# A change to a kernel

A Trainium2 kernel in Tile for eight cores. Each change is traced through the code before it is run; then its result is given, and at the end why.

## The inputs

From the reference program:

~~~python
kernel_name = 'mk_seq_preln_d1_jaxref_r8_dd3721'
_drawn_inputs = setup_float32
def setup_float32(seed: int=0):
    np.random.seed(seed)
    _w = jnp.asarray
    def _L0_attn_setup():
        import jax, jax.numpy as jnp
        import numpy as np
        B, L, D_IN, D_OUT, H, WIN = (1, 256, 128, 128, 16, 64)
        D_H = D_OUT // H
        key = jax.random.key(0)
        ks = jax.random.split(key, 5)
        s = 0.02
        return {'x': jax.random.normal(ks[0], (B, L, D_IN), dtype=jnp.float32), 'Wq': jax.random.normal(ks[1], (D_IN, D_OUT), dtype=jnp.float32) * s, 'Wk': jax.random.normal(ks[2], (D_IN, D_OUT), dtype=jnp.float32) * s, 'Wv': jax.random.normal(ks[3], (D_IN, D_OUT), dtype=jnp.float32) * s, 'Wo': jax.random.normal(ks[4], (D_OUT, D_IN), dtype=jnp.float32) * s}
    _L0_attn_in = _L0_attn_setup()
    def _L0_ffn_setup():
        import jax, jax.numpy as jnp
        import numpy as np
        TOP_K = 2
        CAPACITY_FACTOR = 1.0
        key = jax.random.key(0)
        ks = jax.random.split(key, 4)
        sl, bs, hs, ffn, E = (256, 8, 128, 512, 8)
        x = jax.random.normal(ks[0], (sl, bs, hs), dtype=jnp.float32)
        w_router = jax.random.normal(ks[1], (hs, E), dtype=jnp.float32) * 0.02
        w1 = jax.random.normal(ks[2], (E, hs, ffn), dtype=jnp.float32) * 0.02
        w2 = jax.random.normal(ks[3], (E, ffn, hs), dtype=jnp.float32) * 0.02
        bias = jnp.zeros((1, 1, hs), dtype=jnp.float32)
        return {'x': x, 'w_router': w_router, 'w1': w1, 'w2': w2, 'bias': bias}
    _L0_ffn_in = _L0_ffn_setup()
    _d = {'L0_attn_x': _L0_attn_in['x'], 'L0_attn_Wq': _L0_attn_in['Wq'], 'L0_attn_Wk': _L0_attn_in['Wk'], 'L0_attn_Wv': _L0_attn_in['Wv'], 'L0_attn_Wo': _L0_attn_in['Wo'], 'L0_ffn_w_router': _L0_ffn_in['w_router'], 'L0_ffn_w1': _L0_ffn_in['w1'], 'L0_ffn_w2': _L0_ffn_in['w2'], 'L0_ffn_bias': _L0_ffn_in['bias']}
    _x0 = _d['L0_attn_x']
    _d['L0_attn_x'] = jax.random.normal(jax.random.fold_in(jax.random.key(0), 1), (8, 1024, 128), dtype=_x0.dtype)
    del _x0
    return _d
def setup_float32(seed=0):
    import zlib
    import numpy as np
    out = dict(_drawn_inputs(seed))
    spreads = {'L0_ffn_bias': (0.0, 0.1)}
    factors = {'L0_attn_Wq': 8.0,
     'L0_attn_Wk': 8.0,
     'L0_attn_Wv': 8.0,
     'L0_attn_Wo': 7.971,
     'L0_ffn_w_router': 5.303,
     'L0_ffn_w1': 4.756,
     'L0_ffn_w2': 4.689}
    for name, (base, spread) in spreads.items():
        noise = np.random.default_rng([zlib.crc32(name.encode()), seed]).standard_normal(out[name].shape)
        drawn = base * np.exp(spread * noise) if base else spread * noise
        out[name] = jnp.asarray(drawn.astype(out[name].dtype))
    for name, factor in factors.items():
        out[name] = (out[name] * factor).astype(out[name].dtype)
    return out
def setup_inputs():
    return {k: jnp.asarray(v).astype(jnp.bfloat16) for k, v in setup_float32(0).items()}
~~~

## The kernel

This version passes the check below.

~~~python
import ml_dtypes
import numpy as np
import concourse.bass as bass
from concourse import mybir
F32 = mybir.dt.float32
BF16 = mybir.dt.bfloat16
F16 = mybir.dt.float16
ALU = mybir.AluOpType
AF = mybir.ActivationFunctionType
AX = mybir.AxisListType
CORES = ("core_a", "core_b", "hbm")
SSCALE = 2.0**-16
def input_shard_spec():
    return {"L0_attn_x": (CORES, None, None)}
def _consts():
    p = np.arange(128)
    s = p // 32
    i = p % 32
    ident = np.eye(128)
    selT = (i[:, None] == i[None, :]).astype(np.float32)
    c = np.arange(96)
    age = c[None, :] - i[:, None]
    tri = np.where((age >= 0) & (age < 64), 0.0, -30000.0)
    tri4 = np.tile(tri, (1, 4))
    hm = np.repeat(((p // 8) % 4)[:, None] == np.arange(4)[None, :], 32, axis=1)
    vm = np.repeat(s[:, None] == np.arange(4)[None, :], 8, axis=1)
    ca = np.concatenate([ident, selT, tri4, hm, vm], 1).astype(np.float16)
    iota = np.tile((1000 + np.tile(np.arange(64), 8))[None, :], (128, 1))
    lstrict = (p[:, None] < p[None, :]).astype(np.float32)
    cb = np.concatenate([lstrict, iota], 1).astype(np.float16)
    tb = np.tile(-1e-6 * np.arange(8), (128, 2))
    cf = tb.astype(np.float32)
    sones = (((np.arange(32) // 8)[None, :] == s[:, None]) * SSCALE).astype(ml_dtypes.bfloat16)
    lt = np.repeat((np.arange(8)[None, :] < np.arange(8)[:, None]), 8, axis=1)
    return ca, cb, cf, sones, lt.astype(np.float32)
def kernel(tc, ins, outs):
    nc = tc.nc
    x, out = ins["L0_attn_x"], outs[0]
    pid = nc.sync.partition_id()
    ca_d, cb_d, cf_d, so_d, lt_d = [nc.inline_tensor(a, name=f"cst{k}") for k, a in enumerate(_consts())]
    Q = range(4)
    with (
        tc.tile_pool(name="w", bufs=1) as wp,
        tc.tile_pool(name="act", bufs=1) as ap,
        tc.tile_pool(name="tmp", bufs=2) as tp,
        tc.tile_pool(name="psb", bufs=2, space=bass.MemoryType.PSUM) as pb,
        tc.tile_pool(name="psa", bufs=2, space=bass.MemoryType.PSUM) as pa,
        tc.tile_pool(name="pss", bufs=2, space=bass.MemoryType.PSUM) as pss,
    ):
        big = lambda: pb.tile([128, 2, 512], F32, name="big")
        accb = lambda: pa.tile([128, 512], F32, name="accb")
        sm = lambda: pss.tile([128, 512], F32, name="sm")
        sm16 = lambda: pss.tile([128, 1024], F16, name="sm16", tag="sm")
        xv = x[0].rearrange("(q p c) d -> p q c d", q=4, c=2)
        xs = [ap.tile([128, 2, 128], BF16, name=f"xs{q}") for q in Q]
        ca = wp.tile([128, 800], F16, name="ca")
        cf = wp.tile([128, 16], F32, name="cf")
        cb = wp.tile([128, 640], F16, name="cb")
        sones = wp.tile([128, 32], BF16, name="sones")
        wqkv = [wp.tile([128, 128], BF16, name=f"wqkv{k}") for k in range(4)]
        wr = wp.tile([128, 8], BF16, name="wr")
        bias = wp.tile([128, 128], BF16, name="bias")
        lt = wp.tile([128, 64], F32, name="lt")
        w1 = wp.tile([128, 8, 512], BF16, name="w1")
        w2 = wp.tile([128, 8, 4, 128], BF16, name="w2")
        nc.sync.dma_start(out=xs[0][:], in_=xv[:, 0])
        nc.scalar.dma_start(out=ca[:, 0:128], in_=ca_d[:, 0:128])
        nc.sync.dma_start(out=xs[1][:], in_=xv[:, 1])
        nc.scalar.dma_start(out=wqkv[0][:], in_=ins["L0_attn_Wq"][:, :])
        nc.sync.dma_start(out=wqkv[1][:], in_=ins["L0_attn_Wk"][:, :])
        nc.scalar.preload_act_table_set("natural_log_exp_and_others")
        nc.sync.dma_start(out=wqkv[2][:], in_=ins["L0_attn_Wv"][:, :])
        nc.sync.dma_start(out=ca[:, 128:800], in_=ca_d[:, 128:800])
        nc.sync.dma_start(out=xs[2][:], in_=xv[:, 2])
        nc.sync.dma_start(out=xs[3][:], in_=xv[:, 3])
        nc.sync.dma_start(out=sones[:], in_=so_d[:, :])
        nc.sync.dma_start(out=wqkv[3][:], in_=ins["L0_attn_Wo"][:, :])
        nc.sync.dma_start(out=wr[:], in_=ins["L0_ffn_w_router"][:, :])
        nc.sync.dma_start(out=cf[:], in_=cf_d[:, :])
        nc.sync.dma_start(out=cb[:], in_=cb_d[:, :])
        nc.sync.dma_start(out=bias[:], in_=ins["L0_ffn_bias"][0].broadcast_to([128, 128]))
        nc.sync.dma_start(out=lt[:], in_=lt_d[bass.ds(pid, 1), :].broadcast_to([128, 64]))
        for e2 in range(2):
            es = slice(4 * e2, 4 * e2 + 4)
            nc.sync.dma_start(out=w1[:, es], in_=ins["L0_ffn_w1"][es].rearrange("e h f -> h e f"))
        for e2 in range(2):
            es = slice(4 * e2, 4 * e2 + 4)
            nc.sync.dma_start(out=w2[:, es], in_=ins["L0_ffn_w2"][es].rearrange("e (f c) h -> f e c h", c=4))
        ident, selT, tri4 = ca[:, 0:128], ca[:, 128:256], ca[:, 256:640]
        hm = ca[:, 640:768].rearrange("p (s i) -> p s i", s=4)
        vm = ca[:, 768:800].rearrange("p (s d) -> p s d", s=4)
        lstrict, iota = cb[:, 0:128], cb[:, 128:640]
        ones = wp.tile([128, 128], F16, name="ones")
        mhalf = wp.tile([128, 2], F32, name="mhalf")
        nc.gpsimd.memset(mhalf[:], -0.5)
        eps = wp.tile([128, 1], F32, name="eps")
        nc.vector.memset(eps[:], 1e-5)
        nc.vector.memset(ones[:], 1.0)
        def bn(src):
            st = tp.tile([128, 2, 6], F32, name="st", bufs=4)
            mv = tp.tile([128, 2, 2], F32, name="mv", bufs=8)
            for c in range(2):
                nc.vector.bn_stats(out=st[:, c], in_=src[:, c])
            for c in range(2):
                nc.vector.bn_aggr(out=mv[:, c], in_=st[:, c])
            return mv
        def rstd_act(mv):
            r = tp.tile([128, 2], F32, name="rstd", bufs=8)
            nc.scalar.activation(r[:], mv[:, :, 1], AF.Ln, bias=eps[:])
            nc.scalar.activation(r[:], r[:], AF.Exp, scale=-0.5)
            return r
        def rstd_pool(mv):
            r = tp.tile([128, 2], F32, name="rstd", bufs=8)
            nc.gpsimd.tensor_scalar(out=r[:], in0=mv[:, :, 1], scalar1=1e-5, scalar2=None, op0=ALU.add)
            nc.gpsimd.tensor_tensor(out=r[:], in0=r[:], in1=mhalf[:], op=ALU.pow)
            return r
        def normalize(src, dst, mv, r):
            for c in range(2):
                nc.vector.tensor_scalar(
                    out=dst[:, c], in0=src[:, c], scalar1=mv[:, c, 0:1], scalar2=r[:, c : c + 1],
                    op0=ALU.subtract, op1=ALU.mult,
                )
        qT = [ap.tile([128, 320], F16, name=f"qT{q}") for q in Q]
        kx = [ap.tile([128, 8, 4, 32], F16, name=f"kx{q}") for q in Q]
        vx = [ap.tile([128, 8, 4, 4, 8], F16, name=f"vx{q}") for q in Q]
        kT = [ap.tile([128, 256], F16, name=f"kT{q}") for q in Q]
        vc = [ap.tile([128, 8, 4, 8], F16, name=f"vc{q}") for q in Q]
        xnT = [ap.tile([128, 256], F16, name=f"xnT{q}") for q in Q]
        nc.gpsimd.memset(qT[3][:, 256:320], 0.0)
        S = {}
        def h_bn(q):
            S["mv", q] = bn(xs[q])
            S["r", q] = rstd_act(S["mv", q])
        def h_norm(q):
            xn = tp.tile([128, 2, 128], F16, name="xn", bufs=3)
            normalize(xs[q], xn, S["mv", q], S["r", q])
            ps = sm16()
            for c in range(2):
                nc.tensor.transpose(ps[:, c * 128 : (c + 1) * 128], xn[:, c], ident)
            S["hps", q] = ps
        def h_qk(q):
            nc.vector.tensor_copy(
                out=xnT[q][:].rearrange("p (t c) -> p c t", c=2),
                in_=S["hps", q][:, 0:256].rearrange("p (c t) -> p c t", c=2),
            )
            ps = sm()
            nc.tensor.matmul(ps[:, 0:256], wqkv[0][:], xnT[q][:], start=True, stop=True)
            nc.tensor.matmul(ps[:, 256:512], wqkv[1][:], xnT[q][:], start=True, stop=True)
            nc.scalar.copy(kT[q][:], ps[:, 256:512])
            nc.scalar.copy(qT[q][:, 0:256], ps[:, 0:256])
            if q:
                nc.gpsimd.tensor_copy(out=qT[q - 1][:, 256:320], in_=qT[q][:, 0:64])
        def h_kx(q):
            nc.vector.tensor_tensor(
                out=kx[q][:],
                in0=kT[q][:].rearrange("p (b i) -> p b i", i=32).unsqueeze(2).broadcast_to([128, 8, 4, 32]),
                in1=hm.unsqueeze(1).broadcast_to([128, 8, 4, 32]), op=ALU.mult,
            )
        def h_v(q):
            ps = sm()
            for b in range(8):
                for s in range(4):
                    nc.tensor.matmul(
                        ps[32 * s : 32 * s + 32, 32 * b : 32 * b + 32], xnT[q][:, 32 * b : 32 * b + 32],
                        wqkv[2][:].rearrange("p (g s d) -> p g s d", g=4, s=4)[:, :, s], start=True, stop=True,
                    )
            nc.scalar.copy(vc[q][:].rearrange("p b g d -> p (b g d)"), ps[:, 0:256])
        def h_vx(q):
            sh = [128, 32, 4, 8]
            nc.vector.tensor_tensor(
                out=vx[q][:].rearrange("p b g s d -> p (b g) s d"),
                in0=vc[q][:].rearrange("p b g d -> p (b g) d").unsqueeze(2).broadcast_to(sh),
                in1=vm.unsqueeze(1).broadcast_to(sh), op=ALU.mult,
            )
        acc = [None] * 4
        first = [0] * 4
        tri2 = tri4.rearrange("p (j k c) -> p j k c", j=4, k=3)[:, :, 0:3:2]
        quads = [slice(32 * g, 32 * g + 32) for g in range(4)]
        def sc(G):
            q, u = divmod(G, 2)
            ps = [big(), big()]
            for g in range(4):
                nc.tensor.matmul(
                    ps[g // 2][:, g % 2, 0:384].rearrange("p (j k c) -> p j k c", j=4, k=3)[:, :, 0:3:2],
                    selT[quads[g]], tri2[quads[g]], start=True, stop=False, skip_group_check=True,
                )
            for j in range(4):
                b = 4 * u + j
                for g in range(4):
                    nc.tensor.matmul(
                        ps[g // 2][:, g % 2, j * 96 : (j + 1) * 96], kx[q][quads[g], b].rearrange("p s i -> p (s i)"),
                        qT[q][quads[g], b * 32 : b * 32 + 96], start=False, stop=True, skip_group_check=True,
                    )
            Ps = []
            for gp in range(2):
                P = tp.tile([128, 2, 384], BF16, name="P", bufs=6)
                nc.scalar.activation(P[:], ps[gp][:, :, 0:384], AF.Exp, scale=8.0**-0.5)
                Ps.append(P)
            S["P", G] = Ps
        def pv(G):
            q, u = divmod(G, 2)
            Ps = S["P", G]
            if G == 0:
                acc[0] = accb()
            if u == 1 and q < 3:
                acc[q + 1] = accb()
            for j in range(4):
                b = 4 * u + j
                gb = 8 * q + b
                for qq in (q, q + 1):
                    lo, hi = max(32 * gb, 256 * qq), min(32 * gb + 96, 256 * qq + 256)
                    if lo >= hi or qq > 3:
                        continue
                    for k in range(2):
                        for g in range(4):
                            lhsT = vx[q][:, b, g].rearrange("p s d -> p (s d)") if k == 0 else sones[:]
                            oo = k * 256 - 256 * qq
                            nc.tensor.matmul(
                                acc[qq][quads[g], lo + oo : hi + oo], lhsT,
                                Ps[g // 2][:, g % 2, j * 96 + lo - 32 * gb : j * 96 + hi - 32 * gb],
                                start=(first[qq] < 4), stop=False, skip_group_check=True,
                            )
                            first[qq] += 1
        x2 = [ap.tile([128, 2, 128], F32, name=f"x2{q}") for q in Q]
        xf = [ap.tile([128, 2, 128], F16, name=f"xf{q}") for q in Q]
        sel = ap.tile([128, 4, 2, 8], F16, name="sel")
        lg = ap.tile([128, 4, 2, 8], F32, name="lg")
        m8 = ap.tile([128, 4, 2, 8], F32, name="m8")
        OH = [ap.tile([128, 2, 8, 64], F16, name=f"OH{q}") for q in Q]
        def p_ctx(q):
            ls = tp.tile([128, 256], F32, name="ls")
            nc.scalar.activation(ls[:], acc[q][:, 256:512], AF.Ln)
            nc.scalar.activation(ls[:], ls[:], AF.Exp, scale=-1.0)
            ctx = ap.tile([128, 256], F16, name=f"ctx{q}")
            nc.vector.scalar_tensor_tensor(
                out=ctx[:], in0=acc[q][:, 0:256], scalar=SSCALE, in1=ls[:], op0=ALU.mult, op1=ALU.mult
            )
            S["ctx", q] = ctx
        def p_res(q):
            ps = sm()
            S["pps", q] = ps
            for c in range(2):
                nc.tensor.matmul(
                    ps[:, c * 128 : c * 128 + 128], S["ctx", q][:].rearrange("p (t c) -> p c t", c=2)[:, c], wqkv[3][:],
                    start=True, stop=True,
                )
            nc.vector.tensor_tensor(
                out=x2[q][:], in0=ps[:, 0:256].rearrange("p (c d) -> p c d", c=2), in1=xs[q][:], op=ALU.add
            )
            S["mv2", q] = bn(x2[q])
            S["r2", q] = rstd_pool(S["mv2", q])
        def p_norm(q):
            normalize(x2[q], xf[q], S["mv2", q], S["r2", q])
            nc.gpsimd.tensor_tensor(
                out=x2[q][:], in0=x2[q][:], in1=bias[:].unsqueeze(1).broadcast_to([128, 2, 128]), op=ALU.add
            )
            xt_ps = S["pps", q][:, 256:384].bitcast(F16)
            for c in range(2):
                nc.tensor.transpose(xt_ps[:, c * 128 : (c + 1) * 128], xf[q][:, c], ident)
        def p_rt(q):
            ps = S["pps", q]
            xfT = tp.tile([128, 256], F16, name="xfT")
            nc.vector.tensor_copy(out=xfT[:], in_=ps[:, 256:384].bitcast(F16))
            for c in range(2):
                nc.tensor.matmul(
                    ps[:, 384 + c * 8 : 392 + c * 8], xfT[:, c * 128 : (c + 1) * 128], wr[:], start=True, stop=True
                )
            nc.vector.tensor_tensor(
                out=lg[:, q], in0=ps[:, 384:400].rearrange("p (c e) -> p c e", c=2),
                in1=cf[:].rearrange("p (c e) -> p c e", c=2), op=ALU.add,
            )
            for c in range(2):
                nc.vector.max(out=m8[:, q, c], in_=lg[:, q, c])
            nc.vector.tensor_tensor(
                out=sel[:, q], in0=lg[:, q], in1=m8[:, q, :, 1:2].broadcast_to([128, 2, 8]), op=ALU.is_ge
            )
            nc.tensor.matmul(
                ps[:, 448:464], lstrict, sel[:, q].rearrange("p c e -> p (c e)"), start=True, stop=True
            )
        def p_qv(q):
            ps = S["pps", q]
            qv = tp.tile([128, 2, 8], F16, name="qv", bufs=4)
            S["qv", q] = qv
            nc.vector.scalar_tensor_tensor(
                out=qv[:], in0=sel[:, q], scalar=1000.0, in1=ps[:, 448:464].rearrange("p (c e) -> p c e", c=2),
                op0=ALU.mult, op1=ALU.add,
            )
        def p_oh(q):
            qv = S["qv", q]
            nc.vector.tensor_tensor(
                out=OH[q][:], in0=qv[:].unsqueeze(3).broadcast_to([128, 2, 8, 64]),
                in1=iota.rearrange("p (e j) -> p e j", e=8).unsqueeze(1).broadcast_to([128, 2, 8, 64]), op=ALU.is_equal,
            )
        W16 = ap.tile([128, 4, 2, 8], F16, name="W16")
        ct = ap.tile([128, 8], F32, name="ct")
        cts = ap.tile([128, 8, 8], F32, name="cts")
        rks = ap.tile([128, 64], F32, name="rks")
        ex = ap.tile([128, 8, 8], F32, name="rex")
        def r_send(cc, recv):
            sh = [128, 4, 2, 8]
            cps = sm()
            nc.tensor.matmul(cps[:, 0:64], ones[:], sel[:].rearrange("p q c e -> p (q c e)"), start=True, stop=True)
            nc.vector.tensor_reduce(
                out=ct[:], in_=cps[:, 0:64].rearrange("p (a e) -> p e a", e=8), axis=AX.X, op=ALU.add
            )
            S["inc"] = cc.remote_dma_broadcast_einops(cts[:], ct[:], remote_sem=recv, repeat="R p f -> S p R f")
            rps = sm()
            rv = rps[:, 0:64].rearrange("p (q c e) -> p q c e", q=4, c=2)
            for c in range(2):
                nc.tensor.matmul(
                    rv, lstrict, sel[:, :, c : c + 1].broadcast_to(sh), start=(c == 0), stop=False, skip_group_check=True
                )
            nc.tensor.matmul(rv[:, :, 1], ident, sel[:, :, 0], start=False, stop=False, skip_group_check=True)
            for q in range(3):
                for c in range(2):
                    nc.tensor.matmul(
                        rps[:, 16 * (q + 1) : 64], ones[:],
                        sel[:, q, c : c + 1].broadcast_to([128, 2 * (3 - q), 8]),
                        start=False, stop=False, skip_group_check=True,
                    )
            nc.vector.tensor_copy(out=rks[:], in_=rps[:, 0:64])
        def r_soft():
            l3 = lg[:].rearrange("p q c e -> p (q c) e")
            m3 = m8[:].rearrange("p q c e -> p (q c) e")
            d = tp.tile([128, 8, 8], F32, name="rd")
            nc.vector.tensor_tensor(out=d[:], in0=l3, in1=m3[:, :, 0:1].broadcast_to([128, 8, 8]), op=ALU.subtract)
            t = tp.tile([128, 8, 8], F32, name="rt")
            tanh = nc.scalar.activation(t[:], d[:], AF.Tanh, scale=0.5)
            nc.vector.tensor_scalar(out=d[:], in0=t[:], scalar1=-1.0, scalar2=1.0, op0=ALU.mult, op1=ALU.add)
            nc.vector.reciprocal(out=d[:], in_=d[:])
            nc.vector.scalar_tensor_tensor(out=ex[:], in0=t[:], scalar=1.0, in1=d[:], op0=ALU.add, op1=ALU.mult)
            se = tp.tile([128, 8], F32, name="se")
            nc.vector.tensor_reduce(out=se[:], in_=ex[:], axis=AX.X, op=ALU.add)
            nc.vector.reciprocal(out=se[:], in_=se[:])
            s3 = sel[:].rearrange("p q c e -> p (q c) e")
            nc.vector.tensor_tensor(out=ex[:], in0=ex[:], in1=se[:].unsqueeze(2).broadcast_to([128, 8, 8]), op=ALU.mult)
            nc.vector.tensor_tensor(out=ex[:], in0=ex[:], in1=s3, op=ALU.mult)
        def r_valid(cc, recv):
            cc.wait_inc(recv, S["inc"], acquire=[cts[:]])
            cm = tp.tile([128, 8, 8], F32, name="cm")
            nc.vector.tensor_tensor(out=cm[:], in0=cts[:], in1=lt[:].rearrange("p (a b) -> p a b", a=8), op=ALU.mult)
            base = tp.tile([128, 8], F32, name="base")
            nc.vector.tensor_reduce(out=base[:], in_=cm[:].rearrange("p r e -> p e r"), axis=AX.X, op=ALU.add)
            rk = tp.tile([128, 8, 8], F32, name="rk")
            nc.vector.tensor_tensor(
                out=rk[:], in0=rks[:].rearrange("p (a e) -> p a e", e=8),
                in1=base[:].unsqueeze(1).broadcast_to([128, 8, 8]), op=ALU.add,
            )
            nc.vector.scalar_tensor_tensor(
                out=W16[:].rearrange("p q c e -> p (q c) e"), in0=rk[:], scalar=2047.5, in1=ex[:],
                op0=ALU.is_lt, op1=ALU.mult,
            )
        mine = [ap.tile([128, 256], BF16, name=f"mine{q}") for q in Q]
        every = [ap.tile([128, 8, 256], BF16, name=f"every{q}") for q in Q]
        def f_gather(q):
            xg = tp.tile([128, 8, 2, 64], F16, name="xg")
            S["xg", q] = xg
            ps = big()
            for c in range(2):
                nc.tensor.matmul(
                    ps[:, c], xf[q][:, c], OH[q][:, c].rearrange("p e j -> p (e j)"), start=True, stop=True
                )
            nc.scalar.copy(xg[:].rearrange("p e c j -> p c e j"), ps[:].rearrange("p c (e j) -> p c e j", e=8))
        def f_up(q, e2):
            ps = big()
            for ee in range(2):
                e = 2 * e2 + ee
                for f in range(4):
                    nc.tensor.matmul(
                        ps[:, ee, f * 128 : f * 128 + 128], w1[:, e].rearrange("p (f c) -> p c f", c=4)[:, f],
                        S["xg", q][:, e].rearrange("p c j -> p (c j)"), start=True, stop=True,
                    )
            h = tp.tile([128, 2, 4, 128], BF16, name="hT", bufs=10)
            nc.scalar.activation(h[:].rearrange("p a f s -> p a (f s)"), ps[:], AF.Gelu_apprx_tanh)
            S["h", q, e2] = h
        def f_oht(q):
            tps = sm16()
            for e in range(8):
                for c in range(2):
                    nc.tensor.transpose(tps[64 * c : 64 * c + 64, 128 * e : 128 * e + 128], OH[q][:, c, e], ident)
            OHT = tp.tile([128, 8, 128], F16, name="OHT")
            nc.vector.tensor_copy(out=OHT[:].rearrange("p e t -> p (e t)"), in_=tps[:])
            S["OHT", q] = OHT
            S["ys", q] = tp.tile([128, 8, 128], F16, name="ys")
        def f_ws(q):
            ps = sm()
            for e in range(8):
                for c in range(2):
                    nc.tensor.matmul(
                        ps[64 * c : 64 * c + 64, e : e + 1], OH[q][:, c, e], W16[:, q, c, e : e + 1],
                        start=True, stop=True,
                    )
            ws = tp.tile([128, 8], F32, name="ws")
            nc.vector.tensor_copy(out=ws[:], in_=ps[:, 0:8])
            S["ws", q] = ws
        def f_down(q, e2):
            if e2 % 2 == 0:
                S["y", q] = accb()
            yv = S["y", q][:].rearrange("p (e d) -> p e d", e=4)
            for ee in range(2):
                e = 2 * e2 + ee
                for f in range(4):
                    nc.tensor.matmul(
                        yv[:, e % 4], S["h", q, e2][:, ee, f], w2[:, e, f], start=(f == 0), stop=(f == 3)
                    )
        def f_ys(q, e4):
            yv = S["y", q][:].rearrange("p (e d) -> p e d", e=4)
            nc.vector.tensor_tensor(
                out=S["ys", q][:, 4 * e4 : 4 * e4 + 4], in0=yv,
                in1=S["ws", q][:, 4 * e4 : 4 * e4 + 4].unsqueeze(2).broadcast_to([128, 4, 128]), op=ALU.mult,
            )
        def f_comb(q):
            ops = big()
            for e in range(8):
                for c in range(2):
                    nc.tensor.matmul(
                        ops[:, c, 0:128], S["OHT", q][64 * c : 64 * c + 64, e], S["ys", q][64 * c : 64 * c + 64, e],
                        start=(e == 0), stop=(e == 7),
                    )
            nc.vector.tensor_tensor(
                out=mine[q][:].rearrange("p (c d) -> p c d", c=2), in0=ops[:, :, 0:128], in1=x2[q][:], op=ALU.add
            )
        def ship(q, cc, sem):
            inc = cc.remote_dma_broadcast_einops(every[q][:], mine[q][:], remote_sem=sem, repeat="R p f -> S p R f")
            cc.wait_inc(sem, inc, acquire=[every[q][:]])
            nc.sync.dma_start(
                out=out[:, 256 * q : 256 * q + 256, :].rearrange("r (p c) d -> p r (c d)", c=2), in_=every[q][:]
            )
        ET = mybir.EngineType
        with tc.collective(
            replica_groups=[list(range(8))], shared_outs=[cts[:]] + [e[:] for e in every], sems=5
        ) as cc, tc.manual_schedule(engines={ET.PE, ET.Activation, ET.DVE}):
            h_bn(0)
            h_bn(1)
            h_norm(0)
            h_qk(0)
            h_norm(1)
            h_kx(0)
            h_v(0)
            h_qk(1)
            sc(0)
            h_vx(0)
            h_kx(1)
            h_v(1)
            h_bn(2)
            h_bn(3)
            h_norm(2)
            sc(1)
            pv(0)
            h_vx(1)
            h_qk(2)
            sc(2)
            pv(1)
            h_kx(2)
            h_v(2)
            h_norm(3)
            p_ctx(0)
            sc(3)
            pv(2)
            h_vx(2)
            h_qk(3)
            p_res(0)
            sc(4)
            pv(3)
            h_kx(3)
            h_v(3)
            p_ctx(1)
            p_norm(0)
            sc(5)
            pv(4)
            h_vx(3)
            p_rt(0)
            p_res(1)
            sc(6)
            pv(5)
            p_ctx(2)
            p_qv(0)
            p_oh(0)
            p_norm(1)
            sc(7)
            pv(6)
            p_res(2)
            p_rt(1)
            f_gather(0)
            pv(7)
            p_ctx(3)
            nc.scalar.preload_act_table_set("gelu_apprx_tanh_and_others")
            p_qv(1)
            p_oh(1)
            p_norm(2)
            p_res(3)
            f_up(0, 0)
            p_rt(2)
            f_up(0, 1)
            p_norm(3)
            p_qv(2)
            f_up(0, 2)
            p_rt(3)
            p_qv(3)
            r_send(cc, cc.sems[0])
            f_up(0, 3)
            f_gather(1)
            r_soft()
            f_oht(0)
            p_oh(2)
            p_oh(3)
            for e2 in range(4):
                f_up(1, e2)
                if e2 == 1:
                    f_down(0, 0)
                    f_down(0, 1)
            f_gather(2)
            r_valid(cc, cc.sems[0])
            for q in Q:
                f_ws(q)
                f_ys(q, 0)
                if q < 2:
                    f_up(q + 2, 0)
                f_down(q, 2)
                if q < 2:
                    f_up(q + 2, 1)
                f_down(q, 3)
                f_ys(q, 1)
                if q < 3:
                    f_oht(q + 1)
                if q < 2:
                    f_up(q + 2, 2)
                if q < 3:
                    f_down(q + 1, 0)
                if q < 2:
                    f_up(q + 2, 3)
                f_comb(q)
                if q < 3:
                    f_down(q + 1, 1)
                if q == 0:
                    f_gather(3)
                ship(q, cc, cc.sems[1 + q])
~~~

## The check

Each version is built for the chip and then run in the instruction-level simulator with its race detector on. The run must end, and the outputs must be finite and agree with the reference within bounds. A version can fail by a data race, a semaphore race, a deadlock, NaN or inf, wrong values, a read of memory that it has not written, or a refusal by the build. The simulator fills memory that was never written with NaN and refuses most reads of bytes that still belong to an earlier tile. Tile gives a tile its slot at its first write; tiles of one tag take their slots in the order in which the code first writes them, while other ready work may be reordered; a deadlock over slots is found when the kernel is built.

## Change 1, to the kernel above

~~~diff
--- before.py
+++ after.py
@@ -128,24 +128,36 @@
         xnT = [ap.tile([128, 256], F16, name=f"xnT{q}") for q in Q]
         nc.gpsimd.memset(qT[3][:, 256:320], 0.0)
         S = {}
+        zr = wp.tile([128, 512], F16, name="zr")
+        nc.vector.memset(zr[:], 0.0)
+        wu = big()
+        for k in range(9):
+            nc.tensor.matmul(wu[:, 0], zr[:, 0:128], zr[:], start=True, stop=True)
         def h_bn(q):
             S["mv", q] = bn(xs[q])
+        def h_rs(q):
             S["r", q] = rstd_act(S["mv", q])
         def h_norm(q):
             xn = tp.tile([128, 2, 128], F16, name="xn", bufs=3)
             normalize(xs[q], xn, S["mv", q], S["r", q])
+            S["xn", q] = xn
+        def h_T(q):
             ps = sm16()
             for c in range(2):
-                nc.tensor.transpose(ps[:, c * 128 : (c + 1) * 128], xn[:, c], ident)
+                nc.tensor.transpose(ps[:, c * 128 : (c + 1) * 128], S["xn", q][:, c], ident)
             S["hps", q] = ps
-        def h_qk(q):
+        def h_xt(q):
             nc.vector.tensor_copy(
                 out=xnT[q][:].rearrange("p (t c) -> p c t", c=2),
                 in_=S["hps", q][:, 0:256].rearrange("p (c t) -> p c t", c=2),
             )
+        def h_qk(q):
             ps = sm()
+            S["qk", q] = ps
             nc.tensor.matmul(ps[:, 0:256], wqkv[0][:], xnT[q][:], start=True, stop=True)
             nc.tensor.matmul(ps[:, 256:512], wqkv[1][:], xnT[q][:], start=True, stop=True)
+        def h_cp(q):
+            ps = S["qk", q]
             nc.scalar.copy(kT[q][:], ps[:, 256:512])
             nc.scalar.copy(qT[q][:, 0:256], ps[:, 0:256])
             if q:
@@ -164,7 +176,13 @@
                         ps[32 * s : 32 * s + 32, 32 * b : 32 * b + 32], xnT[q][:, 32 * b : 32 * b + 32],
                         wqkv[2][:].rearrange("p (g s d) -> p g s d", g=4, s=4)[:, :, s], start=True, stop=True,
                     )
-            nc.scalar.copy(vc[q][:].rearrange("p b g d -> p (b g d)"), ps[:, 0:256])
+            S["v", q] = ps
+        def h_vc(q, dve=False):
+            ps = S["v", q]
+            if dve:
+                nc.vector.tensor_copy(out=vc[q][:].rearrange("p b g d -> p (b g d)"), in_=ps[:, 0:256])
+            else:
+                nc.scalar.copy(vc[q][:].rearrange("p b g d -> p (b g d)"), ps[:, 0:256])
         def h_vx(q):
             sh = [128, 32, 4, 8]
             nc.vector.tensor_tensor(
@@ -191,6 +209,9 @@
                         ps[g // 2][:, g % 2, j * 96 : (j + 1) * 96], kx[q][quads[g], b].rearrange("p s i -> p (s i)"),
                         qT[q][quads[g], b * 32 : b * 32 + 96], start=False, stop=True, skip_group_check=True,
                     )
+            S["sc", G] = ps
+        def ex_(G):
+            ps = S["sc", G]
             Ps = []
             for gp in range(2):
                 P = tp.tile([128, 2, 384], BF16, name="P", bufs=6)
@@ -227,16 +248,19 @@
         lg = ap.tile([128, 4, 2, 8], F32, name="lg")
         m8 = ap.tile([128, 4, 2, 8], F32, name="m8")
         OH = [ap.tile([128, 2, 8, 64], F16, name=f"OH{q}") for q in Q]
-        def p_ctx(q):
+        def p_ls(q):
             ls = tp.tile([128, 256], F32, name="ls")
+            S["ls", q] = ls
             nc.scalar.activation(ls[:], acc[q][:, 256:512], AF.Ln)
             nc.scalar.activation(ls[:], ls[:], AF.Exp, scale=-1.0)
+        def p_ctx(q):
+            ls = S["ls", q]
             ctx = ap.tile([128, 256], F16, name=f"ctx{q}")
             nc.vector.scalar_tensor_tensor(
                 out=ctx[:], in0=acc[q][:, 0:256], scalar=SSCALE, in1=ls[:], op0=ALU.mult, op1=ALU.mult
             )
             S["ctx", q] = ctx
-        def p_res(q):
+        def p_wo(q):
             ps = sm()
             S["pps", q] = ps
             for c in range(2):
@@ -244,6 +268,8 @@
                     ps[:, c * 128 : c * 128 + 128], S["ctx", q][:].rearrange("p (t c) -> p c t", c=2)[:, c], wqkv[3][:],
                     start=True, stop=True,
                 )
+        def p_res(q):
+            ps = S["pps", q]
             nc.vector.tensor_tensor(
                 out=x2[q][:], in0=ps[:, 0:256].rearrange("p (c d) -> p c d", c=2), in1=xs[q][:], op=ALU.add
             )
@@ -254,17 +280,24 @@
             nc.gpsimd.tensor_tensor(
                 out=x2[q][:], in0=x2[q][:], in1=bias[:].unsqueeze(1).broadcast_to([128, 2, 128]), op=ALU.add
             )
+        def p_T(q):
             xt_ps = S["pps", q][:, 256:384].bitcast(F16)
             for c in range(2):
                 nc.tensor.transpose(xt_ps[:, c * 128 : (c + 1) * 128], xf[q][:, c], ident)
-        def p_rt(q):
+        def p_xf(q):
             ps = S["pps", q]
             xfT = tp.tile([128, 256], F16, name="xfT")
+            S["xfT", q] = xfT
             nc.vector.tensor_copy(out=xfT[:], in_=ps[:, 256:384].bitcast(F16))
+        def p_lg(q):
+            ps = S["pps", q]
+            xfT = S["xfT", q]
             for c in range(2):
                 nc.tensor.matmul(
                     ps[:, 384 + c * 8 : 392 + c * 8], xfT[:, c * 128 : (c + 1) * 128], wr[:], start=True, stop=True
                 )
+        def p_rt(q):
+            ps = S["pps", q]
             nc.vector.tensor_tensor(
                 out=lg[:, q], in0=ps[:, 384:400].rearrange("p (c e) -> p c e", c=2),
                 in1=cf[:].rearrange("p (c e) -> p c e", c=2), op=ALU.add,
@@ -274,6 +307,8 @@
             nc.vector.tensor_tensor(
                 out=sel[:, q], in0=lg[:, q], in1=m8[:, q, :, 1:2].broadcast_to([128, 2, 8]), op=ALU.is_ge
             )
+        def p_rk(q):
+            ps = S["pps", q]
             nc.tensor.matmul(
                 ps[:, 448:464], lstrict, sel[:, q].rearrange("p c e -> p (c e)"), start=True, stop=True
             )
@@ -285,9 +320,9 @@
                 out=qv[:], in0=sel[:, q], scalar=1000.0, in1=ps[:, 448:464].rearrange("p (c e) -> p c e", c=2),
                 op0=ALU.mult, op1=ALU.add,
             )
-        def p_oh(q):
+        def p_oh(q, eng=None):
             qv = S["qv", q]
-            nc.vector.tensor_tensor(
+            (eng or nc.vector).tensor_tensor(
                 out=OH[q][:], in0=qv[:].unsqueeze(3).broadcast_to([128, 2, 8, 64]),
                 in1=iota.rearrange("p (e j) -> p e j", e=8).unsqueeze(1).broadcast_to([128, 2, 8, 64]), op=ALU.is_equal,
             )
@@ -296,14 +331,18 @@
         cts = ap.tile([128, 8, 8], F32, name="cts")
         rks = ap.tile([128, 64], F32, name="rks")
         ex = ap.tile([128, 8, 8], F32, name="rex")
+        def r_cnt():
+            cps = sm()
+            S["cps"] = cps
+            nc.tensor.matmul(cps[:, 0:64], ones[:], sel[:].rearrange("p q c e -> p (q c e)"), start=True, stop=True)
         def r_send(cc, recv):
-            sh = [128, 4, 2, 8]
-            cps = sm()
-            nc.tensor.matmul(cps[:, 0:64], ones[:], sel[:].rearrange("p q c e -> p (q c e)"), start=True, stop=True)
+            cps = S["cps"]
             nc.vector.tensor_reduce(
                 out=ct[:], in_=cps[:, 0:64].rearrange("p (a e) -> p e a", e=8), axis=AX.X, op=ALU.add
             )
             S["inc"] = cc.remote_dma_broadcast_einops(cts[:], ct[:], remote_sem=recv, repeat="R p f -> S p R f")
+        def r_rank():
+            sh = [128, 4, 2, 8]
             rps = sm()
             rv = rps[:, 0:64].rearrange("p (q c e) -> p q c e", q=4, c=2)
             for c in range(2):
@@ -356,10 +395,13 @@
             xg = tp.tile([128, 8, 2, 64], F16, name="xg")
             S["xg", q] = xg
             ps = big()
+            S["gps", q] = ps
             for c in range(2):
                 nc.tensor.matmul(
                     ps[:, c], xf[q][:, c], OH[q][:, c].rearrange("p e j -> p (e j)"), start=True, stop=True
                 )
+        def f_xg(q):
+            ps, xg = S["gps", q], S["xg", q]
             nc.scalar.copy(xg[:].rearrange("p e c j -> p c e j"), ps[:].rearrange("p c (e j) -> p c e j", e=8))
         def f_up(q, e2):
             ps = big()
@@ -370,7 +412,7 @@
                         ps[:, ee, f * 128 : f * 128 + 128], w1[:, e].rearrange("p (f c) -> p c f", c=4)[:, f],
                         S["xg", q][:, e].rearrange("p c j -> p (c j)"), start=True, stop=True,
                     )
-            h = tp.tile([128, 2, 4, 128], BF16, name="hT", bufs=10)
+            h = tp.tile([128, 2, 4, 128], BF16, name="hT", bufs=12)
             nc.scalar.activation(h[:].rearrange("p a f s -> p a (f s)"), ps[:], AF.Gelu_apprx_tanh)
             S["h", q, e2] = h
         def f_oht(q):
@@ -378,6 +420,9 @@
             for e in range(8):
                 for c in range(2):
                     nc.tensor.transpose(tps[64 * c : 64 * c + 64, 128 * e : 128 * e + 128], OH[q][:, c, e], ident)
+            S["tps", q] = tps
+        def f_ohc(q):
+            tps = S["tps", q]
             OHT = tp.tile([128, 8, 128], F16, name="OHT")
             nc.vector.tensor_copy(out=OHT[:].rearrange("p e t -> p (e t)"), in_=tps[:])
             S["OHT", q] = OHT
@@ -390,13 +435,16 @@
                         ps[64 * c : 64 * c + 64, e : e + 1], OH[q][:, c, e], W16[:, q, c, e : e + 1],
                         start=True, stop=True,
                     )
+            S["wps", q] = ps
+        def f_wsc(q):
+            ps = S["wps", q]
             ws = tp.tile([128, 8], F32, name="ws")
             nc.vector.tensor_copy(out=ws[:], in_=ps[:, 0:8])
             S["ws", q] = ws
         def f_down(q, e2):
             if e2 % 2 == 0:
-                S["y", q] = accb()
-            yv = S["y", q][:].rearrange("p (e d) -> p e d", e=4)
+                S["y", q, e2 // 2] = accb()
+            yv = S["y", q, e2 // 2][:].rearrange("p (e d) -> p e d", e=4)
             for ee in range(2):
                 e = 2 * e2 + ee
                 for f in range(4):
@@ -404,19 +452,22 @@
                         yv[:, e % 4], S["h", q, e2][:, ee, f], w2[:, e, f], start=(f == 0), stop=(f == 3)
                     )
         def f_ys(q, e4):
-            yv = S["y", q][:].rearrange("p (e d) -> p e d", e=4)
+            yv = S["y", q, e4][:].rearrange("p (e d) -> p e d", e=4)
             nc.vector.tensor_tensor(
                 out=S["ys", q][:, 4 * e4 : 4 * e4 + 4], in0=yv,
                 in1=S["ws", q][:, 4 * e4 : 4 * e4 + 4].unsqueeze(2).broadcast_to([128, 4, 128]), op=ALU.mult,
             )
         def f_comb(q):
             ops = big()
+            S["ops", q] = ops
             for e in range(8):
                 for c in range(2):
                     nc.tensor.matmul(
                         ops[:, c, 0:128], S["OHT", q][64 * c : 64 * c + 64, e], S["ys", q][64 * c : 64 * c + 64, e],
                         start=(e == 0), stop=(e == 7),
                     )
+        def f_out(q):
+            ops = S["ops", q]
             nc.vector.tensor_tensor(
                 out=mine[q][:].rearrange("p (c d) -> p c d", c=2), in0=ops[:, :, 0:128], in1=x2[q][:], op=ALU.add
             )
@@ -432,106 +483,175 @@
         ) as cc, tc.manual_schedule(engines={ET.PE, ET.Activation, ET.DVE}):
             h_bn(0)
             h_bn(1)
+            h_rs(0)
+            h_rs(1)
             h_norm(0)
+            h_T(0)
+            h_xt(0)
             h_qk(0)
             h_norm(1)
+            h_T(1)
+            h_v(0)
+            h_cp(0)
+            h_vc(0)
+            h_xt(1)
+            h_qk(1)
             h_kx(0)
-            h_v(0)
-            h_qk(1)
+            h_cp(1)
             sc(0)
+            ex_(0)
+            h_bn(2)
+            h_bn(3)
+            h_v(1)
             h_vx(0)
             h_kx(1)
-            h_v(1)
-            h_bn(2)
-            h_bn(3)
+            h_rs(2)
+            h_rs(3)
+            h_vc(1)
+            sc(1)
+            ex_(1)
             h_norm(2)
-            sc(1)
+            h_T(2)
+            h_norm(3)
             pv(0)
+            h_xt(2)
             h_vx(1)
+            h_T(3)
             h_qk(2)
+            h_cp(2)
             sc(2)
+            ex_(2)
+            h_xt(3)
+            h_kx(2)
             pv(1)
-            h_kx(2)
+            h_qk(3)
             h_v(2)
-            h_norm(3)
+            h_cp(3)
+            h_vc(2, True)
+            sc(3)
+            ex_(3)
+            h_vx(2)
+            h_kx(3)
+            pv(2)
+            h_v(3)
+            h_vc(3, True)
+            p_ls(0)
             p_ctx(0)
-            sc(3)
-            pv(2)
-            h_vx(2)
-            h_qk(3)
+            sc(4)
+            ex_(4)
+            h_vx(3)
+            pv(3)
+            p_wo(0)
             p_res(0)
-            sc(4)
-            pv(3)
-            h_kx(3)
-            h_v(3)
+            p_ls(1)
             p_ctx(1)
+            sc(5)
+            ex_(5)
+            pv(4)
+            p_wo(1)
             p_norm(0)
-            sc(5)
-            pv(4)
-            h_vx(3)
-            p_rt(0)
             p_res(1)
             sc(6)
+            p_T(0)
+            ex_(6)
             pv(5)
+            p_xf(0)
+            p_lg(0)
+            p_rt(0)
+            p_norm(1)
+            p_ls(2)
             p_ctx(2)
+            sc(7)
+            p_rk(0)
+            p_T(1)
+            ex_(7)
+            pv(6)
             p_qv(0)
             p_oh(0)
-            p_norm(1)
-            sc(7)
-            pv(6)
+            p_xf(1)
+            p_lg(1)
+            p_wo(2)
+            p_rt(1)
             p_res(2)
-            p_rt(1)
+            p_rk(1)
+            p_qv(1)
+            pv(7)
             f_gather(0)
-            pv(7)
+            p_ls(3)
+            nc.scalar.preload_act_table_set("gelu_apprx_tanh_and_others")
+            f_xg(0)
             p_ctx(3)
-            nc.scalar.preload_act_table_set("gelu_apprx_tanh_and_others")
-            p_qv(1)
-            p_oh(1)
             p_norm(2)
+            p_wo(3)
             p_res(3)
+            p_T(2)
             f_up(0, 0)
+            p_xf(2)
+            p_lg(2)
             p_rt(2)
             f_up(0, 1)
+            p_rk(2)
             p_norm(3)
             p_qv(2)
+            p_T(3)
             f_up(0, 2)
+            p_xf(3)
+            p_lg(3)
             p_rt(3)
+            r_cnt()
+            p_rk(3)
+            r_send(cc, cc.sems[0])
             p_qv(3)
-            r_send(cc, cc.sems[0])
+            f_oht(0)
             f_up(0, 3)
+            p_oh(1)
             f_gather(1)
+            f_xg(1)
+            f_ohc(0)
+            f_down(0, 0)
+            f_down(0, 1)
+            f_down(0, 2)
+            r_rank()
+            f_up(1, 0)
             r_soft()
-            f_oht(0)
+            f_down(0, 3)
+            f_up(1, 1)
             p_oh(2)
+            f_oht(1)
             p_oh(3)
-            for e2 in range(4):
-                f_up(1, e2)
-                if e2 == 1:
-                    f_down(0, 0)
-                    f_down(0, 1)
+            f_ohc(1)
+            f_up(1, 2)
             f_gather(2)
+            f_xg(2)
+            f_up(1, 3)
             r_valid(cc, cc.sems[0])
+            f_ws(0)
+            f_wsc(0)
+            f_up(2, 0)
             for q in Q:
-                f_ws(q)
                 f_ys(q, 0)
-                if q < 2:
-                    f_up(q + 2, 0)
-                f_down(q, 2)
+                f_ys(q, 1)
+                if q < 3:
+                    f_ws(q + 1)
+                    f_wsc(q + 1)
+                    f_down(q + 1, 0)
+                    f_down(q + 1, 1)
                 if q < 2:
                     f_up(q + 2, 1)
-                f_down(q, 3)
-                f_ys(q, 1)
+                f_comb(q)
+                f_out(q)
                 if q < 3:
-                    f_oht(q + 1)
+                    f_down(q + 1, 2)
                 if q < 2:
                     f_up(q + 2, 2)
+                    f_oht(q + 2)
+                    f_ohc(q + 2)
                 if q < 3:
-                    f_down(q + 1, 0)
+                    f_down(q + 1, 3)
                 if q < 2:
                     f_up(q + 2, 3)
-                f_comb(q)
-                if q < 3:
-                    f_down(q + 1, 1)
                 if q == 0:
                     f_gather(3)
+                    f_xg(3)
+                    f_up(3, 0)
                 ship(q, cc, cc.sems[1 + q])
~~~

### Trace

**Step 1. Hunks in order.**
- Head helpers: `zr` (1 KiB), `wu = big()`, nine matmuls into `wu[:, 0]`; `h_bn`, `h_norm`, `h_qk` split into `h_rs`, `h_T`, `h_xt`, `h_cp`. Tags `big`, `sm`, `xn`, `rstd`.
- `h_v`/`h_vc`: the copy is split off, optionally on `nc.vector`.
- `sc`/`ex_`: the Exp is split off; tags `big`, `P`.
- `p_wo`, `p_T`, `p_xf`, `p_lg`, `p_rk`: parts of one `pps` bank; `p_ls` is split from `p_ctx`; tags `sm`, `ls`, `xfT`.
- `p_oh(q, eng=None)`: engine choice.
- `r_cnt`, `r_rank`: split from `r_send`; two `sm` tiles.
- `f_xg`, `f_ohc`, `f_wsc`, `f_out`: evacuations split off; `hT` goes 10 to 12; `S["y", q, e2 // 2]` is keyed by half.
- Main sequence: a new order for PE, Activation and DVE.

**Step 2. Warm-up.** `wu[:, 0]` is 512 fp32, one bank, and `zr` is zeroed before `zr[:, 0:128]` is read. Nothing reads `wu`. It takes the first `big` slot; `sc(0)` takes the other and then this one after the nine matmuls. PSUM stays at 2×2 + 2 + 2 = 8 banks. Could it block? Its only input is a memset that waits on nothing, so no cycle starts here.

**Step 3. `sm`, a tag with two slots and many users.** Order of first writes: hps0, qk0, hps1, v0, qk1, v1, hps2, hps3, qk2, qk3, v2, v3, pps0, pps1, pps2, pps3, cps, tps0, rps, tps1, wps0, wps1, tps2, wps2, tps3, wps3. Each needs a free slot, so, once both are taken, one of the two holders finished.
- v0 needs qk0 freed by `h_cp(0)` or hps1 freed by `h_xt(1)`, both written after `h_v(0)`. Does that close a cycle? `h_cp(0)` sits on ACT behind `h_rs(0)` and `h_rs(1)` only and reads qk0 alone, so it runs while PE waits.
- qk1 needs `h_xt(1)`, behind `h_norm(1)` on DVE; `h_T(1)` precedes on PE.
- hps3 needs `h_vc(1)`, on ACT behind `ex_(0)` and `h_rs(3)`; `sc(0)` and `h_v(1)` are earlier on PE.
- qk2 needs `h_xt(2)`, qk3 needs `h_xt(3)`, v2 needs `h_cp(2)`, v3 needs `h_cp(3)`: all written earlier.
- pps0 needs `h_vc(2, True)`, pps1 needs `h_vc(3, True)`; both stand before `p_ctx(0)`.
- pps2: `p_wo(2)` needs `p_qv(0)`, written above it, and `p_rk(0)` stands after `sc(7)`, earlier on PE. pps3: `p_wo(3)` needs `p_qv(1)`; `p_rk(1)` precedes `pv(7)`.
- cps: `r_cnt` needs `p_qv(2)`, just before `p_T(3)`. tps0: `f_oht(0)` needs the reduce in `r_send`, which DVE runs ahead of `p_qv(3)`, the line above, whose rank matmul `p_rk(3)` is earlier on PE.
- rps needs `p_qv(3)`; tps1 needs `f_ohc(0)`; wps0 needs the `rks` copy; wps1 needs `f_ohc(1)`; tps2, wps2, tps3, wps3 need `f_wsc(0)`, `f_wsc(1)`, `f_ohc(2)`, `f_wsc(2)`.
Every release is earlier in its own queue than anything that depends on the waiting PE instruction.

**Step 4. `accb`.** acc0, acc1 (`pv(1)`), acc2 (`pv(3)`), acc3 (`pv(5)`), then y(0,0), y(0,1), y(1,0)… acc0's last writes are in `pv(1)`: block gb=7 covers 224..320 and spills into acc1. `p_ls(0)` and `p_ctx(0)` come before `pv(3)`. `p_ctx(1)` stands after `pv(3)`, acc1's last writer, and before `pv(5)`. y(0,0) needs `p_ctx(2)` and y(0,1), at `f_down(0, 2)`, needs `p_ctx(3)`; both are earlier. In the loop at q=0, `f_ys(0, 0)` and `f_ys(0, 1)` precede `f_down(1, 0)` and `f_down(1, 2)`. With one key, both halves would have shared a name; `S["y", q, e2 // 2]` keeps them apart. At q=2, `f_down(3, 0)` follows `f_ys(2, *)`.

**Step 5. `big`.** Each `sc(G)` needs `ex_(G-1)`, always written first. `f_gather(0)` and `f_up(0, 0)` take the slots of `ex_(7)`; `f_up(0, 1)` needs `f_xg(0)`. Tail: `f_up(2, 0)` needs `f_xg(2)`; `f_up(2, 1)` the Gelu of (1,3); `f_comb(0)` the Gelu of (2,0); `f_up(2, 2)` the Gelu of (2,1); `f_up(2, 3)` needs `f_out(0)`, earlier on DVE; `f_gather(3)` and `f_up(3, 0)` the Gelus of (2,2) and (2,3). At q=1, `f_up(3, 1)` needs `f_xg(3)` and `f_up(3, 3)` needs `f_out(1)`. No turn is missing.

**Step 6. Other rotating tags.** `P` has 6 buffers, two per G, so `ex_(7)` needs `pv(4)`. `xn`: `h_norm(3)` needs `h_T(0)`. `ls`: `p_ls(2)` needs `p_ctx(0)`. `mv` and `rstd` have exactly eight users for eight buffers, `qv` four for four. `hT`: the 13th is (3,0), which needs `f_down(0, 0)`; the 16th is (3,3), which needs `f_down(0, 3)`. `xg`: `f_xg(3)` follows `f_up(1, 3)`. `OHT` 2 follows `f_comb(0)`. `hT` grows by 4 KiB, small against the SBUF the Trainium skill states.

**Step 7. Reads before writes.** The borrowed columns are the delicate part: `sc(1)` with b=7 reads `qT[0]` columns 224..320, and 256..320 come from the Pool copy in `h_cp(1)`. `h_cp(1)` is written before `sc(0)`. `sc(3)` needs `h_cp(2)`, `sc(5)` needs `h_cp(3)`, both earlier; `sc(7)` reads the memset columns. `h_kx(q)` follows `h_cp(q)` and `h_vx(q)` follows `h_vc(q)` for all q. `pv(2)` uses vx1, `pv(4)` vx2, `pv(6)` vx3, all earlier.
Routing: each q runs `p_norm`, `p_T`, `p_xf`, `p_lg`, `p_rt`, `p_rk`, `p_qv` in that order. `r_cnt` reads `sel` after `p_rt(3)`. `f_gather(1)` follows `p_oh(1)`; `f_oht(1)` does too. `r_valid` reads `rks` from `r_rank` and `ex` from `r_soft`, both earlier. `f_down(2, *)` and `f_down(3, *)` find every `S["h"]` entry: (2,0) before the loop, (3,0) at q=0, the rest at q=0 and q=1.

**Step 8. Engines and tables.** `h_vc(..., True)` reads fp32 PSUM on VectorE and writes fp16 SBUF, legal by the Trainium skill's PSUM page. `p_oh` is never given an engine, so it stays on DVE with SBUF operands. The gelu preload now follows `p_ls(3)`, the last Ln/Exp; afterwards ACT runs copies, Tanh and Gelu.

**Step 9. Accumulation bits and cores.** In `pps` the pieces are single start/stop matmuls or transposes on separate columns, so a cleared bit loses no open sum. The open groups in `rps` and `f_comb` each have their bank to themselves; in `acc` both halves share a bank, with one start per quadrant (`first[qq] < 4`). Each semaphore is still used for one broadcast and one wait; `r_send` precedes `r_valid`, and no `wait_inc` stands before the send.

**Step 10. Weighing.** No slot cycle, early read or illegal operand turned up. The riskiest access is `sc(1)` reading `qT[0][:, 256:320]`, closed by `h_cp(1)` ahead of `sc(0)`; next is `f_oht(0)` waiting on a slot of `sm`, closed by the reduce in `r_send` above it. The forecast is a pass, with remaining doubt over the builder's treatment of `wu`, which nothing reads.

Verdict before the run: it passes the check (chance of passing: 88 in 100).

### Result

The version passed the check.

## Why change 1 passed

A near version deadlocked:

~~~text
concourse.bass_interp.DeadlockException: Deadlock detected!
Tile sm_1165 (needed by I-1166, InstMatmult from kernel.py::337) is waiting for a slot of tag 'sm' (without tag= or offset=, a tile's tag is its name) of pool 'pss' (bufs=2); all of that tag's slots are held by sm16_1148, sm_1076.
If the tiles on a line above must be live at the same time, raise bufs= for their tag or give some of them another tag.
Core 0, ins I-1167, InstMatmult from kernel.py::312 deadlocked waiting for instruction I-1166, InstMatmult from kernel.py::337 to start in instruction I-1167
[cut]
~~~

From that version to this one:

~~~diff
--- before.py
+++ after.py
@@ -599,9 +599,9 @@
             p_lg(3)
             p_rt(3)
-            f_oht(0)
             r_cnt()
             p_rk(3)
             r_send(cc, cc.sems[0])
             p_qv(3)
+            f_oht(0)
             f_up(0, 3)
             p_oh(1)
~~~

The tightest place is the two-slot tag `sm` around the router's last chunk. `pps2` is released by `p_qv(2)`, but `pps3` only by `p_qv(3)`, which reads `ps[:, 448:464]`, the output of the PE matmul in `p_rk(3)`. Here `r_cnt()` is the next user and takes `pps2`'s slot. `p_rk(3)`, the reduce in `r_send` and `p_qv(3)` follow, and only then does `f_oht(0)` ask for a slot. Everything that frees it stands earlier in its own queue.

The near version wrote `f_oht(0)` before `r_cnt()`. The transposes then took `pps2`'s slot, held until `f_ohc(0)`, and the count tile needed `pps3`'s. Its first matmul blocked PE, with `p_rk(3)` behind it, so `p_qv(3)` could never free `pps3`.

The message fits: `sm_1165`, needed by I-1166, waits while `sm16_1148` and `sm_1076` hold both slots, and I-1167 waits for I-1166 to start. The hunk headers of change 1 put line 337 at the matmul in `r_cnt` and line 312 at the one in `p_rk`, so `sm_1165` is `cps` and I-1167, the next on PE, is `p_rk(3)`'s matmul. The two holders are then `tps0`, the `sm16` tile, and `pps3`.

The deciding rule, from the check's statement and the message: one tag's tiles get slots in the order of their first writes, so a tile must not wait on a release queued behind its own first write. PE's order here is fixed by `manual_schedule`.

On a chip. No chip run of this version is shown, and a pass in the simulator leaves that open.

The trace in hindsight. The forecast was right. Step 3 decided it: it lists the order "pps3, cps, tps0, rps", in which `cps` comes ahead of `tps0` and takes `pps2`'s slot. In the near version the tile that needed the release of `pps3` was `cps`, and `p_rk(3)` stood behind it on PE. The recounts hold: the 13th `hT` tile is (3,0), `mv` and `rstd` have eight users each, and `b=7` reads columns 224 to 320. Step 10 ranks the `qT[0]` read first and this slot second; the near run shows the second was the tight one. The pass settles its doubt about `wu`, an unread tile that the builder accepts.

To carry over. When PE work is reordered under a fixed schedule, list each PSUM tag's tiles in first-write order. For each one, check that the evacuation freeing its slot, and every matmul feeding that evacuation, is earlier in its own queue than the tile's first write and anything that depends on it.
